# Patch embedding, masked-head attention, gated attention unit and top-2 expert routing

A Trainium2 kernel in raw Bass, and a series of changes to it. Each change is traced through the code, then its result is given.

The kernel runs in two blocks: `front_and_back` embeds patches, applies attention and a gated attention unit and picks two experts per token, and `experts` sends the token rows through a shared network and through the chosen expert networks. `front_and_back` walks `G` groups of 512 tokens, with the first and last trips peeled off by `peeled`, and each group has four sub-tiles of 128 tokens. The tensor engine writes the eight PSUM banks, the scalar and vector engines move the results into SBUF, the gpsimd engine fills constants and computes the normalisation coefficients, and the sync engine issues the loads and stores. Tiles are plain SBUF tensors held open for the whole block, and each engine has its own instruction stream. Order comes from counting semaphores: a producer raises one with `then_inc`, and a consumer waits for a count computed from the group and sub-tile index.

## The kernel

This version passes the check below. Parts that the changes do not touch are left out, as marked.

~~~python
from contextlib import ExitStack
import concourse.bass as bass
from concourse import mybir
F32 = mybir.dt.float32
I32 = mybir.dt.int32
U32 = mybir.dt.uint32
ALU = mybir.AluOpType
ACT = mybir.ActivationFunctionType
AX = mybir.AxisListType
P = 128
B, CH, IMG, PATCH = 64, 3, 128, 16
EMB, HEADS = 192, 12
L = (IMG // PATCH) ** 2
T = B * L
HD = EMB // HEADS
PAIRS = HEADS // 2
GT = 512
G = T // GT
SUB = GT // P
NT = T // P
KP = CH * PATCH * PATCH // P
HC = EMB // 2
E_GAU, S_GAU = 384, 128
EC = E_GAU // P
NE, TOPK = 8, 2
HID = 4 * EMB
HK = HID // P
SLOTS = (T * TOPK) // P + NE - 1
ROW = EMB + 2
VH = HD + 1
EPS = 1e-5
WUV = 2 * E_GAU + 2 * S_GAU
def declare(nc):
    shapes = dict(
        patches=[G, P, KP, GT], w_conv=[P, KP, EMB], b_conv=[HC, 2], w_qkv=[HC + 1, 2, 3 * EMB],
        head_mask=[P, 2], w_o=[HC + 1, 2, EMB], w_uv=[HC + 1, 2, WUV], ln_gamma=[HC, 2], ln_beta=[HC, 2],
        qk_gain=[P, 2, 2], qk_shift=[P, 2, 2], rope=[P, 2, L], rel_bias=[P, P], w_gau=[P, EC, EMB],
        b_gau=[1, EMB], w_route=[HC, 2, NE], w1=[HC + 1, NE, 2, HID], w2=[P, NE, HK, EMB], b2=[1, NE * EMB],
        ws1=[HC + 1, 2, HID], ws2=[P, HK, EMB], bs2=[1, EMB], consts=[P, 2 * P + NE + SLOTS],
    )
    d = {k: nc.dram_tensor(k, s, F32, kind="ExternalInput").ap() for k, s in shapes.items()}
    d["pad_rows"] = nc.dram_tensor("pad_rows", [P, ROW], F32, kind="ExternalInput").ap()
    d["token_ids"] = nc.dram_tensor("token_ids", [P, NT], F32, kind="ExternalInput").ap()
    d["out"] = nc.dram_tensor("out", [T + P, EMB], F32, kind="ExternalOutput").ap()
    d["x3t"] = nc.dram_tensor("x3t", [G, HC, 2, GT], F32, kind="Internal").ap()
    d["slot_rows"] = nc.dram_tensor("slot_rows", [(SLOTS + 1) * P, ROW], F32, kind="Internal").ap()
    return d
def least(eng, sem, n):
    if not isinstance(n, int) or n > 0:
        eng.wait_ge(sem, n)
def apart(eng, passed):
    eng.sem_inc(passed, 1)
def build_program(nc, d):
    with ExitStack() as whole:
        def keep(name, shape, dt=F32):
            return whole.enter_context(nc.sbuf_tensor(name, shape, dt))
        psum = whole.enter_context(nc.psum_tensor("psum", [P, 8, 512], F32))
        h2_all = keep("h2_all", [P, NT, EMB])
        x3_all = keep("x3_all", [P, NT, ROW])
        top_all = keep("top_all", [P, NT, TOPK])
        idx_all = keep("idx_all", [P, NT, TOPK])
        consts = keep("consts_sb", [P, 2 * P + NE + SLOTS])
        ident = consts[:, 0:P]
        with ExitStack() as scope:
            front_and_back(nc, d, scope, psum, h2_all, x3_all, top_all, idx_all, consts, ident)
        with ExitStack() as scope:
            experts(nc, d, scope, psum, h2_all, x3_all, top_all, idx_all, consts, ident)
def front_and_back(nc, d, scope, psum, h2_all, x3_all, top_all, idx_all, consts, ident):
    def sb(name, shape, dt=F32):
        return scope.enter_context(nc.sbuf_tensor(name, shape, dt))
    def sem(name):
        return scope.enter_context(nc.semaphore(name))
    w_conv = sb("w_conv_sb", [P, KP, EMB])
    b_conv = sb("b_conv_sb", [HC, 2])
    w_qkv = sb("w_qkv_sb", [HC + 1, 2, 3 * EMB])
    head_mask = sb("head_mask_sb", [P, 2])
    w_o = sb("w_o_sb", [HC + 1, 2, EMB])
    w_uv = sb("w_uv_sb", [HC + 1, 2, WUV])
    gamma = sb("gamma_sb", [HC, 2])
    beta = sb("beta_sb", [HC, 2])
    qk_gain = sb("qk_gain_sb", [P, 2, 2])
    qk_shift = sb("qk_shift_sb", [P, 2, 2])
    rope = sb("rope_sb", [P, 2, L])
    rel_bias = sb("rel_bias_sb", [P, P])
    w_gau = sb("w_gau_sb", [P, EC, EMB])
    b_gau = sb("b_gau_sb", [P, EMB])
    w_route = sb("w_route_sb", [HC, 2, NE])
    rope_tab = sb("rope_tab", [P, 3, 2, L])
    minus_half = sb("minus_half", [P, SUB])
    eps = sb("eps", [P, SUB])
    one = sb("one", [P, SUB])
    minus_one = sb("minus_one", [P, SUB])
    patches = sb("patches_sb", [P, KP, GT])
    tok_t = sb("tok_t", [HC + 1, 2, GT])
    q_a = sb("q_a", [P, GT // L, 2, L])
    q_b = sb("q_b", [P, GT // L, 2, L])
    k_a = sb("k_a", [P, 4, GT])
    k_b = sb("k_b", [P, 2, GT])
    v_ones = sb("v_ones", [P, SUB, PAIRS, 2, 2 * VH])
    row_max = sb("row_max", [P, 2, 2, PAIRS])
    probs = sb("probs", [P, 2, PAIRS, 2, L])
    probs_t = sb("probs_t", [P, 2, PAIRS, P])
    inv_sum = sb("inv_sum", [P, 2, PAIRS, 2])
    att = sb("att", [P, 2, 2, PAIRS, HD])
    att_t = sb("att_t", [HC + 1, 2, 2, P])
    h1 = sb("h1", [P, SUB, EMB])
    stats1 = sb("stats1", [P, SUB, 6])
# ... lines 108 to 138 left out
    gau_done, x3_turned, route_done, fold_done = sem("gau_done"), sem("x3_turned"), sem("route_done"), sem("fold_done")
    const_ready, fold_ready = sem("const_ready"), sem("fold_ready")
    tok_ready = sem("tok_ready")
    qk_by_act, qk_by_dve = sem("qk_by_act"), sem("qk_by_dve")
    v_by_act, v_by_dve = sem("v_by_act"), sem("v_by_dve")
    max_ready, shifted, exp_done = sem("max_ready"), sem("shifted"), sem("exp_done")
    probs_t_act, probs_t_dve = sem("probs_t_act"), sem("probs_t_dve")
    inv_ready, att_ready, att_t_ready, h1_ready = sem("inv_ready"), sem("att_ready"), sem("att_t_ready"), sem("h1_ready")
    stat_step, var1_ready, coef_step, coef1_ready = sem("stat_step"), sem("var1_ready"), sem("coef_step"), sem("coef1_ready")
    xn_ready, h1_plus_act, h1_plus_ready = sem("xn_ready"), sem("h1_plus_act"), sem("h1_plus_ready")
    xn_t_ready, tanh_ready, silu_ready = sem("xn_t_ready"), sem("tanh_ready"), sem("silu_ready")
    rope_1_ready, rope_2_half, rope_2_ready, rope_ready = sem("rope_1_ready"), sem("rope_2_half"), sem("rope_2_ready"), sem("rope_ready")
    biased_ready, kern_ready, gated_ready = sem("biased_ready"), sem("kern_ready"), sem("gated_ready")
    h2_ready, var2_ready, coef2_ready, x3_ready, x3_t_ready = sem("h2_ready"), sem("var2_ready"), sem("coef2_ready"), sem("x3_ready"), sem("x3_t_ready")
    logits_read, best_step, routed = sem("logits_read"), sem("best_step"), sem("routed")
    dve_passed = sem("dve_passed")
    h2_kept, x3_kept, x3_t_kept = sem("h2_kept"), sem("x3_kept"), sem("x3_t_kept")
    weights = [
        (w_conv, d["w_conv"]), (b_conv, d["b_conv"]), (w_qkv, d["w_qkv"]), (head_mask, d["head_mask"]),
        (w_o, d["w_o"]), (w_uv, d["w_uv"]), (gamma, d["ln_gamma"]), (beta, d["ln_beta"]),
        (qk_gain, d["qk_gain"]), (qk_shift, d["qk_shift"]), (rope, d["rope"]), (rel_bias, d["rel_bias"]),
        (w_gau, d["w_gau"]), (w_route, d["w_route"]), (consts, d["consts"]),
    ]
    N_WEIGHTS = len(weights) + 1
    ALL_WEIGHTS = 16 * N_WEIGHTS
    N_FOLDS = 13
    N_CONST = 13
    def peeled(eng, first, both, last):
        first(0)
        with eng.Fori(1, G) as g:
            both(g)
        last(G - 1)
    def images(t):
        return t.rearrange("p (i n) -> p i n", n=L)
    def by_image(t):
        return t[:].rearrange("p q (i n) -> p q i n", n=L)
    def of_base(t):
        return t.rearrange("p (i n) -> p i n", n=L).unsqueeze(1).broadcast_to([P, 2, GT // L, L])
    def table(i):
        return rope_tab[:, i, :, :].unsqueeze(2).broadcast_to([P, 2, GT // L, L])
    def v_dest(half, i):
        t = v_ones[64 * i:64 * i + 64, 2 * half:2 * half + 2, :, i, :]
        return t.rearrange("p s a (h e) -> p (s a) h e", e=VH)[:, :, :, 0:HD]
    def v_src(half, i):
        t = psum[64 * i:64 * i + 64, half, 0:2 * EMB]
        return t.rearrange("p (a h e) -> p a h e", h=2, e=HD)
    def score_banks(s):
        return 2 * (s % 2)
    block = scope.enter_context(nc.Block())
    @block.sync
    def _(sp):
        sp.dma_start(patches[:], d["patches"][0]).then_inc(patches_in, 16)
        for tile, src in weights:
            sp.dma_start(tile[:], src).then_inc(weights_in, 16)
        sp.dma_start(b_gau[:], d["b_gau"].broadcast_to([P, EMB])).then_inc(weights_in, 16)
        sp.dma_start(d["slot_rows"].rearrange("(s p) w -> s p w", p=P),
                     d["pad_rows"].unsqueeze(0).broadcast_to([SLOTS + 1, P, ROW])).then_inc(pads_in, 16)
        sp.dma_start(x3_all[:, :, EMB + 1:EMB + 2], d["token_ids"].unsqueeze(2),
                     allow_slow_non_contiguous=True).then_inc(pads_in, 16)
        def load_patches(g):
            sp.wait_ge(conv_done, 2 * g)
            sp.dma_start(patches[:], d["patches"][bass.ds(g, 1)].rearrange("a p c t -> p (a c) t")).then_inc(patches_in, 16)
        def store(g):
            sp.wait_ge(h2_ready, 2 * g + 2)
            sp.dma_start(h2_all[:, bass.ds(SUB * g, SUB), :], h2[:]).then_inc(h2_kept, 16)
            sp.wait_ge(x3_ready, SUB * g + SUB)
            sp.dma_start(x3_all[:, bass.ds(SUB * g, SUB), 0:EMB], x3[:]).then_inc(x3_kept, 16)
            sp.wait_ge(x3_t_ready, 2 * g + 2)
            sp.dma_start(d["x3t"][bass.ds(g, 1)].rearrange("a p c t -> p (a c) t"), x3_t[:]).then_inc(x3_t_kept, 16)
        load_patches_next = load_patches
        def both(g):
            load_patches_next(g)
            store(g - 1)
        peeled(sp, lambda g: None, both, store)
        sp.wait_ge(pads_in, 32)
        sp.wait_ge(h2_kept, 16 * G)
        sp.wait_ge(x3_kept, 16 * G)
        sp.wait_ge(x3_t_kept, 16 * G)
    @block.gpsimd
    def _(pool):
        cleared = [q_b[:], k_a[:], k_b[:], v_ones[:]]
        ones = [tok_t[HC:HC + 1, 0, :], xn_t[HC:HC + 1, 0, :], att_t[HC:HC + 1, :, 0, :]]
        ones += [v_ones[64 * i:64 * i + 64, :, :, i, HD::VH] for i in range(2)]
        for n, tile in enumerate(cleared + ones):
            pool.memset(tile, 0.0 if n < len(cleared) else 1.0).then_inc(const_ready, 1)
            pool.wait_ge(const_ready, n + 1)
        for n, (tile, value) in enumerate(((minus_half, -0.5), (eps, EPS), (one, 1.0), (minus_one, -1.0))):
            pool.memset(tile[:], value).then_inc(const_ready, 1)
            pool.wait_ge(const_ready, len(cleared + ones) + n + 1)
        def coef1(g):
            pool.wait_ge(var1_ready, g + 1)
            if not isinstance(g, int) or g > 0:
                pool.wait_ge(xn_ready, SUB * g)
                pool.wait_ge(h1_plus_act, SUB * g)
            n = 7 * g
            def step(ins):
                nonlocal n
                n = n + 1
                ins.then_inc(coef_step, 1)
                pool.wait_ge(coef_step, n)
            mean, var = mean_var1[:, :, 0], mean_var1[:, :, 1]
            step(pool.tensor_tensor(coef[:, 1, :], coef[:, 0, :], minus_half[:], ALU.pow))
            step(pool.tensor_tensor(coef[:, 2, :], coef[:, 1, :], coef[:, 1, :], ALU.mult))
            step(pool.tensor_tensor(coef[:, 2, :], coef[:, 2, :], var, ALU.mult))
            step(pool.tensor_tensor(coef[:, 2, :], coef[:, 2, :], eps[:], ALU.add))
            step(pool.tensor_tensor(coef[:, 3, :], coef[:, 2, :], minus_half[:], ALU.pow))
            step(pool.tensor_tensor(coef[:, 4, :], mean, coef[:, 1, :], ALU.mult))
            step(pool.tensor_tensor(coef[:, 5, :], coef[:, 4, :], minus_one[:], ALU.mult))
            pool.tensor_tensor(coef[:, 6, :], coef[:, 1, :], one[:], ALU.add).then_inc(coef1_ready, 1)
            pool.tensor_tensor(coef[:, 7, :], coef[:, 1, :], coef[:, 3, :], ALU.mult).then_inc(coef1_ready, 1)
        def add_b_gau(g):
            pool.wait_ge(h1_plus_act, SUB * g + SUB)
            pool.tensor_tensor(h1_plus[:], h1_plus[:], b_gau[:].unsqueeze(1).broadcast_to([P, SUB, EMB]), ALU.add)\
                .then_inc(h1_plus_ready, 1)
        def rope_second(g):
            pool.wait_ge(silu_ready, 9 * g + 5)
            least(pool, rope_ready, g)
            pool.tensor_tensor(by_image(rope_2), of_base(base[:, 1, :]), table(1), ALU.mult).then_inc(rope_2_half, 1)
            pool.wait_ge(rope_2_half, g + 1)
            pool.tensor_tensor(by_image(rope_2), by_image(rope_2), table(2), ALU.add).then_inc(rope_2_ready, 1)
        def coef2_of(g):
            pool.wait_ge(var2_ready, g + 1)
            least(pool, x3_ready, SUB * g)
            pool.tensor_tensor(coef2[:, 1, :], coef2[:, 0, :], minus_half[:], ALU.pow).then_inc(coef2_ready, 1)
        def front(g):
            coef1(g)
            add_b_gau(g)
        def both(g):
            rope_second(g - 1)
            coef2_of(g - 1)
            coef1(g)
            add_b_gau(g)
        def back(g):
            rope_second(g)
            coef2_of(g)
        pool.wait_ge(weights_in, ALL_WEIGHTS)
        pool.wait_ge(fold_ready, N_FOLDS)
        peeled(pool, front, both, back)
    @block.scalar
    def _(act):
        def conv_out(g, j):
            act.wait_ge(conv_done, 2 * g + j + 1)
            least(act, v_done, 2 * g)
            act.activation(tok_t[0:HC, j, :], psum[0:HC, j, :], ACT.Identity, bias=b_conv[:, j:j + 1]).then_inc(tok_ready, 1)
        def qk_out(g):
            least(act, scores_done, SUB * g)
            act.wait_ge(qk_done, 3 * g + 1)
            for h in range(2):
                act.activation(q_a[:, :, h, :], images(psum[:, 2, :]), ACT.Copy, scale=head_mask[:, h:h + 1]).then_inc(qk_by_act, 1)
            act.wait_ge(qk_done, 3 * g + 2)
            for a in range(2):
                act.activation(k_b[32 * a:32 * a + 32, a, :], psum[64 + 32 * a:96 + 32 * a, 3, :], ACT.Copy).then_inc(qk_by_act, 1)
            act.wait_ge(qk_done, 3 * g + 3)
            act.activation(k_a[0:32, 0, :], psum[0:32, 4, :], ACT.Copy).then_inc(qk_by_act, 1)
        def v_out(g):
            least(act, pv_done, SUB * g)
            for half in range(2):
                act.wait_ge(v_done, 2 * g + half + 1)
                act.activation(v_dest(half, 0), v_src(half, 0), ACT.Copy).then_inc(v_by_act, 1)
        def exp(g, s):
            act.wait_ge(shifted, SUB * g + s + 1)
            x = probs[:, s % 2, :, :, :]
            act.activation(x, x, ACT.Exp).then_inc(exp_done, 1)
        def probs_t_out(g, s):
            act.wait_ge(probs_turned, SUB * g + s + 1)
            least(act, pv_done, SUB * g + s - 1)
            act.activation(probs_t[:, s % 2, 0:3, :], psum[:, score_banks(s), 0:384], ACT.Copy).then_inc(probs_t_act, 1)
        def att_t_out(g, s):
            act.wait_ge(att_turned, SUB * g + s + 1)
            least(act, proj_done, SUB * g + s - 1)
            act.activation(att_t[0:HC, s % 2, :, :].rearrange("p h (i q) -> p i h q", i=2),
                           psum[0:HC, 5, 0:2 * P].rearrange("p (i h q) -> p i h q", i=2, h=2), ACT.Copy)\
               .then_inc(att_t_ready, 1)
        def h1_out(g, s):
            act.wait_ge(proj_done, SUB * g + s + 1)
            least(act, xn_ready, SUB * g)
            least(act, h1_plus_act, SUB * g)
            act.activation(h1[:, s, :], psum[:, 4, 0:EMB], ACT.Copy).then_inc(h1_ready, 1)
        def residual(g):
            act.wait_ge(coef1_ready, 2 * g + 2)
            least(act, h2_ready, 2 * g)
            for s in range(SUB):
                act.activation(h1_plus[:, s, :], h1[:, s, :], ACT.Identity, scale=coef[:, 6, s:s + 1],
                               bias=coef[:, 5, s:s + 1]).then_inc(h1_plus_act, 1)
        def xn_t_out(g, j):
            act.wait_ge(xn_turned, 2 * g + j + 1)
            least(act, uv_done, 9 * g)
            act.activation(xn_t[0:HC, j, :], psum[0:HC, 6 + j, :], ACT.Copy).then_inc(xn_t_ready, 1)
        def tanh_of(g, k):
            bank, cols = (6 + k % 2, 512) if k < 5 else (6 + k % 2, E_GAU)
            act.wait_ge(uv_done, 9 * g + k + 1)
            if k >= 3:
                act.wait_ge(silu_ready, 9 * g + k - 2)
            act.activation(tanh[:, k % 3, 0:cols], psum[:, bank, 0:cols], ACT.Tanh, scale=0.5).then_inc(tanh_ready, 1)
        def x3_t_out(g, j):
            act.wait_ge(x3_turned, 2 * g + j + 1)
            least(act, route_done, g)
            least(act, x3_t_kept, 16 * g)
            act.activation(x3_t[:, j, :], psum[0:HC, 7 - j, :], ACT.Copy).then_inc(x3_t_ready, 1)
# ... lines 338 to 395 left out
        def back(g):
# ... lines 397 to 401 left out
            x3_t_out(g, 1)
        act.wait_ge(weights_in, ALL_WEIGHTS)
        act.wait_ge(const_ready, N_CONST)
        peeled(act, front, both, back)
    @block.tensor
    def _(pe):
        def mm(out, lhs, rhs, start, stop):
            return pe.matmul(out, lhs, rhs, start=start, stop=stop)
# ... lines 410 to 416 left out
        def two(out, lhs, rhs):
            mm(out, lhs(HC + 1, 0), rhs(HC + 1, 0), True, False)
            return mm(out, lhs(HC, 1), rhs(HC, 1), False, True)
        def qk(g, m):
# ... lines 421 to 426 left out
            two(psum[:, 2 + m, :], lambda k, j: w_qkv[0:k, j, P * m:P * m + P],
                lambda k, j: tok_t[0:k, j, :]).then_inc(qk_done, 1)
        def v(g, half):
            for s in range(2):
                m = two(psum[:, half, EMB * s:EMB * s + EMB],
                        lambda k, j: tok_t[0:k, j, P * (2 * half + s):P * (2 * half + s) + P],
                        lambda k, j: w_qkv[0:k, j, 2 * EMB:3 * EMB])
            m.then_inc(v_done, 1)
        def scores(g, s):
            pe.wait_ge(qk_by_act, 5 * g + 5)
            pe.wait_ge(qk_by_dve, 5 * g + 5)
            if s == 0:
                pe.wait_ge(v_by_act, 2 * g + 2)
# ... lines 440 to 449 left out
        def turn_probs(g, s):
            pe.wait_ge(exp_done, SUB * g + s + 1)
            for a in range(PAIRS):
                out = psum[:, score_banks(s) + a // 3, P * (a % 3):P * (a % 3) + P]
                m = pe.transpose(out, probs[:, s % 2, a].rearrange("p i k -> p (i k)"), ident)
            m.then_inc(probs_turned, 1)
# ... lines 456 to 470 left out
        def proj(g, s):
            pe.wait_ge(att_t_ready, SUB * g + s + 1)
            two(psum[:, 4, 0:EMB], lambda k, j: att_t[0:k, s % 2, j, :], lambda k, j: w_o[0:k, j, :]).then_inc(proj_done, 1)
        def turn_xn(g, j):
            pe.wait_ge(xn_ready, SUB * g + SUB)
# ... lines 476 to 604 left out
        def back(g):
# ... lines 606 to 616 left out
            route(g)
        pe.wait_ge(weights_in, ALL_WEIGHTS)
        pe.wait_ge(const_ready, N_CONST)
        for n in range(2):
            for j in range(2):
# ... lines 622 to 626 left out
    def _(dve):
        def fold(ins, n):
            ins.then_inc(fold_ready, 1)
            dve.wait_ge(fold_ready, n)
        def prepare():
            dve.wait_ge(fold_done, 1)
            fold(dve.tensor_tensor(w_uv[HC:HC + 1, 0, :].rearrange("p (a b) -> p a b", a=2), psum[0:1, 6:8, :],
                                   w_uv[HC:HC + 1, 0, :].rearrange("p (a b) -> p a b", a=2), ALU.add), 1)
            fold(dve.tensor_scalar(w_uv[0:HC, 0, :], w_uv[0:HC, 0, :], gamma[:, 0:1], None, ALU.mult), 2)
            fold(dve.tensor_scalar(w_uv[0:HC, 1, :], w_uv[0:HC, 1, :], gamma[:, 1:2], None, ALU.mult), 3)
            for q in range(2):
                fold(dve.tensor_scalar(rope_tab[:, 0, q, :], rope[:, 0, :], qk_gain[:, q, 0:1], 0.5, ALU.mult, ALU.mult), 5 * q + 4)
                fold(dve.tensor_scalar(rope_tab[:, 1, q, :], rope[:, 1, :], qk_gain[:, q, 1:2], 0.5, ALU.mult, ALU.mult), 5 * q + 5)
                fold(dve.tensor_scalar(rope_tab[:, 2, q, :], rope[:, 0, :], qk_shift[:, q, 0:1], None, ALU.mult), 5 * q + 6)
                fold(dve.tensor_scalar(biased[:, q, 0:L], rope[:, 1, :], qk_shift[:, q, 1:2], None, ALU.mult), 5 * q + 7)
                fold(dve.tensor_tensor(rope_tab[:, 2, q, :], rope_tab[:, 2, q, :], biased[:, q, 0:L], ALU.add), 5 * q + 8)
        def qk_out(g):
            least(dve, scores_done, SUB * g)
            dve.wait_ge(qk_done, 3 * g + 2)
            for h in range(2):
                dve.tensor_scalar(q_b[0:64, :, h, :], images(psum[0:64, 3, :]), head_mask[0:64, h:h + 1], None, ALU.mult).then_inc(qk_by_dve, 1)
            dve.wait_ge(qk_done, 3 * g + 3)
            for a in range(1, 4):
                dve.tensor_copy(k_a[32 * a:32 * a + 32, a, :], psum[32 * a:32 * a + 32, 4, :]).then_inc(qk_by_dve, 1)
        def v_out(g):
            least(dve, pv_done, SUB * g)
            for half in range(2):
                dve.wait_ge(v_done, 2 * g + half + 1)
                dve.tensor_copy(v_dest(half, 1), v_src(half, 1)).then_inc(v_by_dve, 1)
        def shift(g, s):
            dve.wait_ge(scores_done, SUB * g + s + 1)
            x = psum[:, score_banks(s):score_banks(s) + 2, 0:PAIRS * L].rearrange("p i (a k) -> p i a k", k=L)
# ... lines 659 to 664 left out
        def probs_t_out(g, s):
            dve.wait_ge(probs_turned, SUB * g + s + 1)
            least(dve, pv_done, SUB * g + s - 1)
            dve.tensor_copy(probs_t[:, s % 2, 3:6, :].rearrange("p a q -> p (a q)"), psum[:, score_banks(s) + 1, 0:384]).then_inc(probs_t_dve, 1)
        def normalise(g, s):
# ... lines 670 to 672 left out
            for h in range(2):
                r = slice(64 * h, 64 * h + 64)
                dve.reciprocal(inv_sum[r, s % 2, :, :], o[r, :, :, VH * h + HD]).then_inc(inv_ready, 1)
            dve.wait_ge(inv_ready, 2 * (SUB * g + s + 1))
            for h in range(2):
                r = slice(64 * h, 64 * h + 64)
                dve.tensor_tensor(att[r, s % 2, :, :, :].rearrange("p i a e -> p a i e"), o[r, :, :, VH * h:VH * h + HD],
                                  inv_sum[r, s % 2, :, :].unsqueeze(3).broadcast_to([64, PAIRS, 2, HD]), ALU.mult)\
                   .then_inc(att_ready, 1)
        def moments1(g, s):
            dve.wait_ge(h1_ready, SUB * g + s + 1)
            if s == 0 and (not isinstance(g, int) or g > 0):
                dve.wait_ge(coef1_ready, 2 * g)
            dve.bn_stats(stats1[:, s, :], h1[:, s, :]).then_inc(stat_step, 1)
        def moments1_end(g, stat_base):
            dve.wait_ge(stat_step, stat_base + 4)
            apart(dve, dve_passed)
            for s in range(SUB):
                ins = dve.bn_aggr(mean_var1[:, s, :], stats1[:, s, :]).then_inc(stat_step, 1)
            dve.wait_ge(stat_step, stat_base + 8)
            dve.tensor_scalar(coef[:, 0, :], mean_var1[:, :, 1], EPS, None, ALU.add).then_inc(var1_ready, 1)
        def xn_out(g):
            dve.wait_ge(coef1_ready, 2 * g + 2)
            least(dve, xn_turned, 2 * g)
            for s in range(SUB):
                dve.tensor_scalar(xn[:, s, :], h1[:, s, :], mean_var1[:, s, 0:1], coef[:, 7, s:s + 1],
                                  ALU.subtract, ALU.mult).then_inc(xn_ready, 1)
        def silu(g, k):
            bank, cols = (6 + k % 2, 512) if k < 5 else (6 + k % 2, E_GAU)
            dve.wait_ge(tanh_ready, 9 * g + k + 1)
            if k == 4:
# ... lines 704 to 709 left out
        def rope_first(g):
            dve.wait_ge(silu_ready, 9 * g + 4)
            dve.tensor_tensor(by_image(rope_1), of_base(base[:, 0, :]), table(0), ALU.mult).then_inc(rope_1_ready, 1)
        def rope_out(g):
            dve.wait_ge(rope_1_ready, g + 1)
            dve.wait_ge(rope_2_ready, g + 1)
            least(dve, gqk_done, g)
            dve.tensor_tensor(qk_t[:], rope_1[:], rope_2[:], ALU.add).then_inc(rope_ready, 1)
        def kern_out(g):
            dve.wait_ge(gqk_done, g + 1)
            least(dve, kv_done, EC * g)
            dve.scalar_tensor_tensor(biased[:], psum[:, 7, :].rearrange("p (s n) -> p s n", n=P), 1.0 / L,
                                     rel_bias[:].unsqueeze(1).broadcast_to([P, SUB, P]), ALU.mult, ALU.add).then_inc(biased_ready, 1)
            dve.wait_ge(biased_ready, g + 1)
            dve.scalar_tensor_tensor(kern[:], biased[:], 0.0, biased[:], ALU.max, ALU.mult).then_inc(kern_ready, 1)
        def gate_out(g, c):
            dve.wait_ge(kv_done, EC * g + c + 1)
            least(dve, gau_done, 2 * g)
            dve.scalar_tensor_tensor(gated[:, c, :], u_t[:, c, :], 0.25, psum[:, 6 + c % 2, :], ALU.mult, ALU.mult)\
               .then_inc(gated_ready, 1)
        def h2_out(g, half):
# ... lines 731 to 733 left out
            s = slice(2 * half, 2 * half + 2)
            dve.tensor_tensor(h2[:, s, :], psum[:, 7 - half, 0:2 * EMB].rearrange("p (s e) -> p s e", e=EMB),
                              h1_plus[:, s, :], ALU.add).then_inc(h2_ready, 1)
        def moments2(g, stat_base):
            dve.wait_ge(h2_ready, 2 * g + 2)
            least(dve, coef2_ready, g)
            for s in range(SUB):
                dve.bn_stats(stats2[:, s, :], h2[:, s, :]).then_inc(stat_step, 1)
            dve.wait_ge(stat_step, stat_base + 4)
            apart(dve, dve_passed)
            for s in range(SUB):
                dve.bn_aggr(mean_var2[:, s, :], stats2[:, s, :]).then_inc(stat_step, 1)
            dve.wait_ge(stat_step, stat_base + 8)
            dve.tensor_scalar(coef2[:, 0, :], mean_var2[:, :, 1], EPS, None, ALU.add).then_inc(var2_ready, 1)
        def x3_out(g):
            dve.wait_ge(coef2_ready, g + 1)
            least(dve, x3_kept, 16 * g)
            least(dve, x3_turned, 2 * g)
            for s in range(SUB):
                dve.tensor_scalar(x3[:, s, :], h2[:, s, :], mean_var2[:, s, 0:1], coef2[:, 1, s:s + 1],
                                  ALU.subtract, ALU.mult).then_inc(x3_ready, 1)
        def choose(g):
            n = 9 * g
            dve.wait_ge(route_done, g + 1)
            dve.tensor_copy(logits[:], psum[:, 7, 0:SUB * NE].rearrange("p (s e) -> p s e", e=NE)).then_inc(logits_read, 1)
            dve.wait_ge(logits_read, g + 1)
            apart(dve, dve_passed)
            for s in range(SUB):
                dve.max(best[:, s, :], logits[:, s, :]).then_inc(best_step, 1)
            dve.wait_ge(best_step, 8 * g + 4)
            apart(dve, dve_passed)
            for s in range(SUB):
                dve.max_index(best_at[:, s, :], best[:, s, :], logits[:, s, :]).then_inc(best_step, 1)
            dve.wait_ge(best_step, 8 * g + 8)
            dve.tensor_copy(top_all[:, bass.ds(SUB * g, SUB), :], best[:, :, 0:TOPK]).then_inc(routed, 1)
            dve.tensor_copy(idx_all[:, bass.ds(SUB * g, SUB), :], best_at[:, :, 0:TOPK]).then_inc(routed, 1)
        def front(g):
            qk_out(g)
            v_out(g)
            shift(g, 0)
# ... lines 774 to 830 left out
        def back(g):
# ... lines 832 to 845 left out
            choose(g)
        dve.wait_ge(weights_in, ALL_WEIGHTS)
        dve.wait_ge(const_ready, N_CONST)
        prepare()
        peeled(dve, front, both, back)
        dve.wait_ge(routed, 2 * G)
def experts(nc, d, scope, psum, h2_all, x3_all, top_all, idx_all, consts, ident):
    def sb(name, shape, dt=F32):
        return scope.enter_context(nc.sbuf_tensor(name, shape, dt))
    def sem(name):
        return scope.enter_context(nc.semaphore(name))
# ... lines 857 to 896 left out
    ones_ready, mask_ready, ranks_done, route_step = sem("ones_ready"), sem("mask_ready"), sem("ranks_done"), sem("route_step")
    gap_ready, gap_exp, table_ready = sem("gap_ready"), sem("gap_exp"), sem("table_ready")
    rows_ready, gate_set, dispatched = sem("rows_ready"), sem("gate_set"), sem("dispatched")
    meta_in = sem("meta_in")
    x_slot_in = [sem("x_slot_in0"), sem("x_slot_in1")]
    x_turned, x_t_ready = sem("x_turned"), sem("x_t_ready")
    h_done, h_by_act, h_by_dve = sem("h_done"), sem("h_by_act"), sem("h_by_dve")
    h_turned, h_t_by_act, h_t_by_dve = sem("h_turned"), sem("h_t_by_act"), sem("h_t_by_dve")
    y_done, y_plain_ready, y_ready = sem("y_done"), sem("y_plain_ready"), sem("y_ready")
    tokens_ready, added, pool_passed = sem("tokens_ready"), sem("added"), sem("pool_passed")
    HALF = HID // 2
    def groups(eng, body):
        body(0)
        with eng.Fori(1, G) as g:
            body(g)
    def slots(eng, step):
        step(1, 1, 0)
        step(2, 0, 1)
        with eng.Fori(1, (SLOTS - 1) // 2) as i:
            step(2 * i + 1, 1, i)
            step(2 * i + 2, 0, i + 1)
    block = scope.enter_context(nc.Block())
    @block.sync
    def _(sp):
        sp.dma_start(x3_t[0:HC], d["x3t"][0]).then_inc(x3t_in, 16)
        sp.dma_start(ws1[:], d["ws1"]).then_inc(shared_in, 16)
        sp.dma_start(ws2[:], d["ws2"]).then_inc(shared_in, 16)
        sp.dma_start(bs2[:], d["bs2"].broadcast_to([P, EMB])).then_inc(shared_in, 16)
        sp.dma_start(w1[:], d["w1"]).then_inc(experts_in, 16)
        sp.dma_start(w2[:], d["w2"]).then_inc(experts_in, 16)
        sp.dma_start(b2[:].rearrange("p e n -> p (e n)"), d["b2"].broadcast_to([P, NE * EMB])).then_inc(experts_in, 16)
        with sp.Fori(1, G) as g:
            sp.wait_ge(hs_done, HK * g)
            sp.dma_start(x3_t[0:HC], d["x3t"][bass.ds(g, 1)].rearrange("a p c t -> p (a c) t")).then_inc(x3t_in, 16)
            sp.wait_ge(shared_ready, SUB * g)
            sp.dma_start(d["out"][bass.ds(GT * (g - 1), GT), :].rearrange("(s p) e -> p s e", p=P),
                         h2_all[:, bass.ds(SUB * (g - 1), SUB), :]).then_inc(out_stored, 16)
        sp.wait_ge(shared_ready, SUB * G)
        sp.dma_start(d["out"][GT * (G - 1):GT * G, :].rearrange("(s p) e -> p s e", p=P),
                     h2_all[:, SUB * (G - 1):SUB * G, :]).then_inc(out_stored, 16)
        sp.wait_ge(dispatched, 16 * TOPK * NT)
        def load(s, par):
            sp.dma_start(x_slot[:, par, :], d["slot_rows"][bass.ds(P * s, P), 0:EMB]).then_inc(x_slot_in[par], 16)
        load(0, 0)
        load(1, 1)
        sp.dma_start(meta[:], d["slot_rows"][0:SLOTS * P, EMB:ROW].rearrange("(s p) w -> p s w", p=P),
                     allow_slow_non_contiguous=True).then_inc(meta_in, 16)
        with sp.Fori(0, (SLOTS - 1) // 2) as i:
            sp.wait_ge(x_turned, 2 * i + 1)
            load(2 * i + 2, 0)
            sp.wait_ge(x_turned, 2 * i + 2)
            load(2 * i + 3, 1)
        sp.wait_ge(out_stored, 16 * G)
    @block.gpsimd
    def _(pool):
        for n, tile in enumerate((ones[:], x3_t[HC:HC + 1, 0, :], x_slot_t[HC:HC + 1, :, 0, :])):
            pool.memset(tile, 1.0).then_inc(ones_ready, 1)
            pool.wait_ge(ones_ready, n + 1)
        pool.wait_ge(rows_ready, 1)
        for k in range(TOPK):
            pool.wait_ge(gate_set, k + 1)
            for t in range(NT):
                pool.indirect_dma_start(out=d["slot_rows"], out_offset=bass.IndirectOffsetOnAxis(ap=rows[:, k, t:t + 1], axis=0),
                                        in_=x3_all[:, t, :], in_offset=None).then_inc(dispatched, 16)
        pool.wait_ge(out_stored, 16 * G)
        pool.wait_ge(meta_in, 16)
        def add_rows(s, par, half):
            least(pool, added, 16 * s)
            apart(pool, pool_passed)
            pool.tensor_copy(tokens[:, par:par + 1], meta[:, bass.ds(s, 1), 1].bitcast(U32)).then_inc(tokens_ready, 1)
            pool.wait_ge(tokens_ready, s + 1)
            pool.wait_ge(y_ready, s + 1)
            apart(pool, pool_passed)
            pool.indirect_dma_start(out=d["out"], out_offset=bass.IndirectOffsetOnAxis(ap=tokens[:, par:par + 1], axis=0),
                                    in_=y_gated[:, par, :], in_offset=None, compute_op=ALU.add).then_inc(added, 16)
        add_rows(0, 0, 0)
        slots(pool, add_rows)
        pool.wait_ge(added, 16 * SLOTS)
    @block.scalar
    def _(act):
        def hs_out(g):
            least(act, ys_done, SUB * g)
            for c in range(0, HK, 2):
                act.wait_ge(hs_done, HK * g + c + 1)
                act.activation(hs_t[:, c, :], psum[:, c % 3, :], ACT.Relu).then_inc(hs_by_act, 1)
        act.wait_ge(gap_ready, 1)
        act.activation(gate[:, 2, :], gap[:], ACT.Exp).then_inc(gap_exp, 1)
        groups(act, hs_out)
        def x_t_out(s, par):
            act.wait_ge(x_turned, s + 1)
            least(act, h_done, s - 1)
            act.activation(x_slot_t[0:HC, par, :, :].rearrange("p j t -> p (j t)"), psum[0:HC, 0, 0:2 * P], ACT.Copy).then_inc(x_t_ready, 1)
        def h_out(s, par):
            act.wait_ge(h_done, s + 1)
            least(act, h_turned, s - 1)
            act.activation(h_slot[:, par, 0:HALF], psum[:, 1, 0:HALF], ACT.Relu).then_inc(h_by_act, 1)
        def h_t_out(s, par):
            act.wait_ge(h_turned, s + 1)
            least(act, y_done, s - 1)
            act.activation(h_slot_t[:, par, 0:3, :].rearrange("p c t -> p (c t)"), psum[:, 3, 0:HALF], ACT.Copy).then_inc(h_t_by_act, 1)
        def y_out(s, par):
            act.wait_ge(y_plain_ready, s + 1)
            least(act, added, 16 * (s - 1))
            act.activation(y_gated[:, par, :], y_plain[:, par, :], ACT.Copy, scale=meta[:, bass.ds(s, 1), 0]).then_inc(y_ready, 1)
        def step(s, par, half):
            h_out(s, par)
            y_out(s - 1, 1 - par)
            x_t_out(s + 1, 1 - par)
            h_t_out(s, par)
        act.wait_ge(ones_ready, 3)
        act.wait_ge(meta_in, 16)
        x_t_out(0, 0)
        h_out(0, 0)
        x_t_out(1, 1)
        h_t_out(0, 0)
        slots(act, step)
        y_out(SLOTS - 1, 0)
    @block.tensor
    def _(pe):
        def two(out, lhs, rhs):
            pe.matmul(out, lhs(HC + 1, 0), rhs(HC + 1, 0), start=True, stop=False)
            return pe.matmul(out, lhs(HC, 1), rhs(HC, 1), start=False, stop=True)
        def hs(g):
            pe.wait_ge(x3t_in, 16 * (g + 1))
            for c in range(HK):
# ... lines 1022 to 1025 left out
                else:
                    pe.wait_ge(hs_by_dve if c == 4 else hs_by_act, 3 * g + (2 if c == 5 else 1))
                two(psum[:, c % 3, :], lambda k, j: ws1[0:k, j, P * c:P * c + P], lambda k, j: x3_t[0:k, j, :]).then_inc(hs_done, 1)
        def ys_of(g):
# ... lines 1030 to 1037 left out
        def shared(g):
            hs(g)
            ys_of(g)
# ... lines 1041 to 1045 left out
        pe.matmul(psum[:, 6, 0:NT * NE], tri, flat, start=True, stop=True)
        pe.matmul(psum[:, 7, 0:NT * NE], ones[:], flat, start=True, stop=True).then_inc(ranks_done, 1)
        ys_of(0)
        with pe.Fori(1, G) as g:
            shared(g)
        def expert(s):
            return pe.value_load(slot_expert[0:1, bass.ds(s, 1)], min_val=0, max_val=NE - 1)
# ... lines 1053 to 1076 left out
        def y(s, par, e):
# ... lines 1078 to 1083 left out
            m.then_inc(y_done, 1)
        def step(s, par, half):
            before, now = expert(s - 1), expert(s)
            h(s, par, now)
            y(s - 1, 1 - par, before)
            turn_x(s + 1, 1 - par, half + par)
            turn_h(s, par)
# ... lines 1091 to 1100 left out
    def _(dve):
        steps = [0]
        def link(ins):
            steps[0] += 1
            ins.then_inc(route_step, 1)
            dve.wait_ge(route_step, steps[0])
        def by_token(x):
            return x.unsqueeze(1).broadcast_to([P, NT, NE])
        dve.tensor_tensor(gap[:], top_all[:, :, 1], top_all[:, :, 0], ALU.subtract).then_inc(gap_ready, 1)
        for k in range(TOPK):
            link(dve.tensor_tensor(chosen[:, k], by_token(experts_iota), idx_all[:, :, k].unsqueeze(2).broadcast_to([P, NT, NE]),
                                   ALU.is_equal))
        dve.tensor_tensor(mask[:], chosen[:, 0], chosen[:, 1], ALU.add).then_inc(mask_ready, 1)
        dve.wait_ge(gap_exp, 1)
        link(dve.tensor_scalar(gap[:], gate[:, 2, :], 1.0, None, ALU.add))
# ... lines 1116 to 1118 left out
        def hs_out(g):
            least(dve, ys_done, SUB * g)
            for c in range(1, HK, 2):
                dve.wait_ge(hs_done, HK * g + c + 1)
                dve.tensor_scalar(hs_t[:, c, :], psum[:, c % 3, :], 0.0, None, ALU.max).then_inc(hs_by_dve, 1)
        def ys_out(g):
            for s in range(SUB):
                dve.wait_ge(ys_done, SUB * g + s + 1)
                dve.tensor_tensor(ys[:, s % 2, :], psum[:, 3 + s % 2, 0:EMB], bs2[:], ALU.add).then_inc(ys_step, 1)
                dve.wait_ge(ys_step, SUB * g + s + 1)
                row = h2_all[:, bass.ds(SUB * g + s, 1), :].rearrange("p a e -> p (a e)")
                dve.scalar_tensor_tensor(row, ys[:, s % 2, :], 0.1 * TOPK, row, ALU.mult, ALU.add).then_inc(shared_ready, 1)
        dve.wait_ge(shared_in, 48)
        hs_out(0)
# ... lines 1133 to 1160 left out
        link(dve.tensor_reduce(slot_expert_f[:], past[:], AX.X, ALU.add))
        dve.tensor_scalar(slot_expert[:], slot_expert_f[:], float(NE - 1), None, ALU.min).then_inc(table_ready, 1)
        ys_out(0)
        with dve.Fori(1, G) as g:
# ... lines 1165 to 1168 left out
        def h_out(s, par):
            dve.wait_ge(h_done, s + 1)
            least(dve, h_turned, s - 1)
            dve.tensor_scalar(h_slot[:, par, HALF:], psum[:, 2, 0:HALF], 0.0, None, ALU.max).then_inc(h_by_dve, 1)
        def h_t_out(s, par):
            dve.wait_ge(h_turned, s + 1)
            least(dve, y_done, s - 1)
            dve.tensor_copy(h_slot_t[:, par, 3:6, :].rearrange("p c t -> p (c t)"), psum[:, 4, 0:HALF]).then_inc(h_t_by_dve, 1)
        def y_out(s, par):
            e = dve.value_load(slot_expert[0:1, bass.ds(s, 1)], min_val=0, max_val=NE - 1)
            dve.wait_ge(y_done, s + 1)
            least(dve, y_ready, s - 1)
            dve.tensor_tensor(y_plain[:, par, :], psum[:, 5 + par, 0:EMB],
                              b2[:, bass.ds(e, 1), :].rearrange("p a n -> p (a n)"), ALU.add).then_inc(y_plain_ready, 1)
        def step(s, par, half):
            h_out(s, par)
            y_out(s - 1, 1 - par)
            h_t_out(s, par)
# ... lines 1187 to 1192 left out
def lay_out(x):
    import numpy as np
    a = {k: np.asarray(v) for k, v in x.items()}
    def halves(w, bias=None):
        n = w.shape[1]
        t = np.zeros((HC + 1, 2, n), w.dtype)
# ... lines 1199 to 1228 left out
    consts = np.concatenate([
        np.eye(P), np.triu(np.ones((P, P)), 1), np.tile(np.arange(NE), (P, 1)), np.tile(P * np.arange(SLOTS), (P, 1)),
# ... lines 1231 to 1254 left out
~~~

## The check

Each version is built for the chip and then run in the instruction-level simulator with its race detector on. The run must end, and the outputs must be finite and agree with the reference within bounds. A version can fail by a data race (a PSUM bank conflict among them), a semaphore race, a deadlock, NaN or inf, wrong values, a read of memory that it has not written, or a refusal by the build. The simulator fills memory that was never written with NaN and refuses most reads of bytes that still belong to an earlier tile.

## Change 1, to the kernel above

~~~diff
--- before.py
+++ after.py
@@ -642,11 +642,13 @@
                 fold(dve.tensor_tensor(rope_tab[:, 2, q, :], rope_tab[:, 2, q, :], biased[:, q, 0:L], ALU.add), 5 * q + 8)
         def qk_out(g):
             least(dve, scores_done, SUB * g)
+            dve.wait_ge(qk_done, 3 * g + 1)
+            dve.tensor_scalar(q_a[:, :, 1, :], images(psum[:, 2, :]), head_mask[:, 1:2], None, ALU.mult).then_inc(qk_by_dve, 1)
             dve.wait_ge(qk_done, 3 * g + 2)
-            for h in range(2):
-                dve.tensor_scalar(q_b[0:64, :, h, :], images(psum[0:64, 3, :]), head_mask[0:64, h:h + 1], None, ALU.mult).then_inc(qk_by_dve, 1)
+            dve.tensor_scalar(q_b[0:64, :, 1, :], images(psum[0:64, 3, :]), head_mask[0:64, 1:2], None, ALU.mult).then_inc(qk_by_dve, 1)
+            dve.tensor_copy(k_b[32:64, 1, :], psum[96:128, 3, :]).then_inc(qk_by_dve, 1)
             dve.wait_ge(qk_done, 3 * g + 3)
-            for a in range(1, 4):
+            for a in range(2, 4):
                 dve.tensor_copy(k_a[32 * a:32 * a + 32, a, :], psum[32 * a:32 * a + 32, 4, :]).then_inc(qk_by_dve, 1)
         def v_out(g):
             least(dve, pv_done, SUB * g)
~~~

The change rewrites the vector engine's `qk_out` to write half 1 of `q_a`, half 1 of `q_b`, `k_b[32:64, 1, :]` and two blocks of `k_a`. Two things are to be checked: whether every block of `q_b` and `k_a` that `scores` needs still receives its projected values, and whether each region of `q_a` and `k_b` has a single writer between ordered reads.

The removed loops filled half 0 of `q_b` and `k_a[32:64, 1, :]`. The new lines write half 1 of `q_b` and blocks 2 and 3 of `k_a`, and the scalar engine's `qk_out` writes block 0 of `k_a` only. The dropped blocks keep the zeros of the gpsimd memsets. The increments are 1 + 1 + 1 + 2, so `pe.wait_ge(qk_by_dve, 5 * g + 5)` still passes. This is a wrong-value fault, visible only when outputs are compared.

`q_a[:, :, 1, :]` and `k_b[32:64, 1, :]` now have two writers. Their sources matter earlier. The scalar engine reads `psum[:, 2, :]` after `act.wait_ge(qk_done, 3 * g + 1)`, and the new vector instruction reads the same bank, partitions 0 to 127, after the same count.

In group 0 that count releases both engines, and no wait stands between them. The Trainium skill's PSUM page rules out two engines on one bank and quadrant together, reads included. The scalar read for half 0 already collides, before either double write.

Verdict: it fails with a data race.

Result: the version failed with a data race.

~~~text
PsumBankConflict: PSUM bank conflict (core 0): Activation READ(psum) and the earlier DVE READ(psum) both use PSUM bank 2, partitions 0-31, and nothing orders them: the earlier instruction is DVE instruction #14 and engine Activation is only synchronized with DVE instructions through #13. Two engines may not access one 2048-byte PSUM bank within the same 32-partition quadrant at the same time, reads included and whether or not their bytes overlap (here partitions 0-127 on DVE and 0-127 on Activation): the bank is one single-ported RAM per partition and the hardware does not arbitrate. On trn2 the NEFF runs to completion and NRT reports TRAINIUM_NC_ERROR_TYPE_PSUM_COLLISION (NRT_EXEC_COMPLETED_WITH_ERR, code 1004), a colliding read can return corrupted data and a colliding Activation or DVE write is mostly dropped; measured for every pairing of a PE write, an Activation read or write and a DVE read or write in one block, clean across quadrants and across banks. Order the two with a semaphore wait, or put them on different banks. (neuron-cc's scheduler fences such pairs, in a pass concourse does not run; Tile serializes the accesses to each PSUM bank.)
[cut]
~~~

## Change 2, to the kernel above

~~~diff
--- before.py
+++ after.py
@@ -162,7 +162,7 @@
     N_WEIGHTS = len(weights) + 1
     ALL_WEIGHTS = 16 * N_WEIGHTS
     N_FOLDS = 13
-    N_CONST = 13
+    N_CONST = 10
     def peeled(eng, first, both, last):
         first(0)
         with eng.Fori(1, G) as g:
@@ -222,9 +222,8 @@
         for n, tile in enumerate(cleared + ones):
             pool.memset(tile, 0.0 if n < len(cleared) else 1.0).then_inc(const_ready, 1)
             pool.wait_ge(const_ready, n + 1)
-        for n, (tile, value) in enumerate(((minus_half, -0.5), (eps, EPS), (one, 1.0), (minus_one, -1.0))):
-            pool.memset(tile[:], value).then_inc(const_ready, 1)
-            pool.wait_ge(const_ready, len(cleared + ones) + n + 1)
+        pool.memset(minus_half[:], -0.5).then_inc(const_ready, 1)
+        pool.wait_ge(const_ready, N_CONST)
         def coef1(g):
             pool.wait_ge(var1_ready, g + 1)
             if not isinstance(g, int) or g > 0:
@@ -240,11 +239,11 @@
             step(pool.tensor_tensor(coef[:, 1, :], coef[:, 0, :], minus_half[:], ALU.pow))
             step(pool.tensor_tensor(coef[:, 2, :], coef[:, 1, :], coef[:, 1, :], ALU.mult))
             step(pool.tensor_tensor(coef[:, 2, :], coef[:, 2, :], var, ALU.mult))
-            step(pool.tensor_tensor(coef[:, 2, :], coef[:, 2, :], eps[:], ALU.add))
+            step(pool.tensor_scalar(coef[:, 2, :], coef[:, 2, :], EPS, None, ALU.add))
             step(pool.tensor_tensor(coef[:, 3, :], coef[:, 2, :], minus_half[:], ALU.pow))
             step(pool.tensor_tensor(coef[:, 4, :], mean, coef[:, 1, :], ALU.mult))
-            step(pool.tensor_tensor(coef[:, 5, :], coef[:, 4, :], minus_one[:], ALU.mult))
-            pool.tensor_tensor(coef[:, 6, :], coef[:, 1, :], one[:], ALU.add).then_inc(coef1_ready, 1)
+            step(pool.tensor_scalar(coef[:, 5, :], coef[:, 4, :], -1.0, None, ALU.mult))
+            pool.tensor_scalar(coef[:, 6, :], coef[:, 1, :], 1.0, None, ALU.add).then_inc(coef1_ready, 1)
             pool.tensor_tensor(coef[:, 7, :], coef[:, 1, :], coef[:, 3, :], ALU.mult).then_inc(coef1_ready, 1)
         def add_b_gau(g):
             pool.wait_ge(h1_plus_act, SUB * g + SUB)
~~~

The change gives three steps of `coef1` immediate operands through `tensor_scalar`, drops the memsets of `eps`, `one` and `minus_one`, and sets `N_CONST` to 10. Two things are to be checked: whether `const_ready` reaches exactly the count that every waiter on `N_CONST` needs, and whether no instruction still reads `eps`, `one` or `minus_one`.

`cleared` holds four tiles and `ones` five, so the loop raises `const_ready` to 9, with `pool.wait_ge(const_ready, n + 1)` after each memset. The memset of `minus_half` adds the tenth increment, and `pool.wait_ge(const_ready, N_CONST)` waits for 10. The scalar, tensor and vector engines wait on the same `N_CONST`. Ten increments meet ten awaited, and each memset is issued only after the one before it has completed.

In `coef1`, `eps[:]`, `minus_one[:]` and `one[:]` were the second operands of three instructions. Those now take `EPS`, `-1.0` and `1.0` as immediates and write the same entries 2, 5 and 6 of `coef`. The two `ALU.pow` steps and `coef2_of` read `minus_half`, which is still filled and waited for. The three tiles stay declared but have no reader there.

Two of the new instructions remain inside `step` and the third still raises `coef1_ready`. `coef_step` therefore gains seven per group and `coef1_ready` two, as `n = 7 * g` and the waits on `2 * g + 2` require.

Verdict: it passes the check.

Result: the version passed the check.

## Change 3, on top of change 2

~~~diff
--- before.py
+++ after.py
@@ -48,8 +48,8 @@
 def least(eng, sem, n):
     if not isinstance(n, int) or n > 0:
         eng.wait_ge(sem, n)
-def apart(eng, passed):
-    eng.sem_inc(passed, 1)
+def apart(eng, sem, n):
+    eng.wait_ge(sem, n)
 def build_program(nc, d):
     with ExitStack() as whole:
         def keep(name, shape, dt=F32):
@@ -87,9 +87,6 @@
     w_route = sb("w_route_sb", [HC, 2, NE])
     rope_tab = sb("rope_tab", [P, 3, 2, L])
     minus_half = sb("minus_half", [P, SUB])
-    eps = sb("eps", [P, SUB])
-    one = sb("one", [P, SUB])
-    minus_one = sb("minus_one", [P, SUB])
     patches = sb("patches_sb", [P, KP, GT])
     tok_t = sb("tok_t", [HC + 1, 2, GT])
     q_a = sb("q_a", [P, GT // L, 2, L])
@@ -151,7 +148,6 @@
     biased_ready, kern_ready, gated_ready = sem("biased_ready"), sem("kern_ready"), sem("gated_ready")
     h2_ready, var2_ready, coef2_ready, x3_ready, x3_t_ready = sem("h2_ready"), sem("var2_ready"), sem("coef2_ready"), sem("x3_ready"), sem("x3_t_ready")
     logits_read, best_step, routed = sem("logits_read"), sem("best_step"), sem("routed")
-    dve_passed = sem("dve_passed")
     h2_kept, x3_kept, x3_t_kept = sem("h2_kept"), sem("x3_kept"), sem("x3_t_kept")
     weights = [
         (w_conv, d["w_conv"]), (b_conv, d["b_conv"]), (w_qkv, d["w_qkv"]), (head_mask, d["head_mask"]),
@@ -685,7 +681,7 @@
             dve.bn_stats(stats1[:, s, :], h1[:, s, :]).then_inc(stat_step, 1)
         def moments1_end(g, stat_base):
             dve.wait_ge(stat_step, stat_base + 4)
-            apart(dve, dve_passed)
+            apart(dve, weights_in, ALL_WEIGHTS)
             for s in range(SUB):
                 ins = dve.bn_aggr(mean_var1[:, s, :], stats1[:, s, :]).then_inc(stat_step, 1)
             dve.wait_ge(stat_step, stat_base + 8)
@@ -739,7 +735,6 @@
             for s in range(SUB):
                 dve.bn_stats(stats2[:, s, :], h2[:, s, :]).then_inc(stat_step, 1)
             dve.wait_ge(stat_step, stat_base + 4)
-            apart(dve, dve_passed)
             for s in range(SUB):
                 dve.bn_aggr(mean_var2[:, s, :], stats2[:, s, :]).then_inc(stat_step, 1)
             dve.wait_ge(stat_step, stat_base + 8)
@@ -756,11 +751,10 @@
             dve.wait_ge(route_done, g + 1)
             dve.tensor_copy(logits[:], psum[:, 7, 0:SUB * NE].rearrange("p (s e) -> p s e", e=NE)).then_inc(logits_read, 1)
             dve.wait_ge(logits_read, g + 1)
-            apart(dve, dve_passed)
             for s in range(SUB):
                 dve.max(best[:, s, :], logits[:, s, :]).then_inc(best_step, 1)
             dve.wait_ge(best_step, 8 * g + 4)
-            apart(dve, dve_passed)
+            apart(dve, weights_in, ALL_WEIGHTS)
             for s in range(SUB):
                 dve.max_index(best_at[:, s, :], best[:, s, :], logits[:, s, :]).then_inc(best_step, 1)
             dve.wait_ge(best_step, 8 * g + 8)
@@ -902,7 +896,7 @@
     h_done, h_by_act, h_by_dve = sem("h_done"), sem("h_by_act"), sem("h_by_dve")
     h_turned, h_t_by_act, h_t_by_dve = sem("h_turned"), sem("h_t_by_act"), sem("h_t_by_dve")
     y_done, y_plain_ready, y_ready = sem("y_done"), sem("y_plain_ready"), sem("y_ready")
-    tokens_ready, added, pool_passed = sem("tokens_ready"), sem("added"), sem("pool_passed")
+    tokens_ready, added = sem("tokens_ready"), sem("added")
     HALF = HID // 2
     def groups(eng, body):
         body(0)
@@ -961,11 +955,11 @@
         pool.wait_ge(meta_in, 16)
         def add_rows(s, par, half):
             least(pool, added, 16 * s)
-            apart(pool, pool_passed)
+            apart(pool, meta_in, 16)
             pool.tensor_copy(tokens[:, par:par + 1], meta[:, bass.ds(s, 1), 1].bitcast(U32)).then_inc(tokens_ready, 1)
             pool.wait_ge(tokens_ready, s + 1)
             pool.wait_ge(y_ready, s + 1)
-            apart(pool, pool_passed)
+            apart(pool, meta_in, 16)
             pool.indirect_dma_start(out=d["out"], out_offset=bass.IndirectOffsetOnAxis(ap=tokens[:, par:par + 1], axis=0),
                                     in_=y_gated[:, par, :], in_offset=None, compute_op=ALU.add).then_inc(added, 16)
         add_rows(0, 0, 0)
~~~

The change turns `apart` into a wait on a given semaphore, removes two of its calls, and deletes `dve_passed`, `pool_passed` and three constant tiles. Two things are to be checked: whether `weights_in` and `meta_in` have reached the awaited values wherever `apart` remains, and whether `bn_aggr` in `moments2` and `max` in `choose` are ordered after their inputs by `stat_step` and `logits_read`.

`weights` has 15 entries and the `b_gau` load makes 16, so `weights_in` reaches 16 * 16 = 256, which is `ALL_WEIGHTS`. The vector engine already waits for 256 ahead of `prepare()`. The calls left in `moments1_end` and `choose` repeat a wait that has passed, and `wait_ge` lowers no count. On gpsimd, `pool.wait_ge(meta_in, 16)` stands before `add_rows(0, 0, 0)`, so both calls in `add_rows` also pass at once.

In `moments2` four `bn_stats` each raise `stat_step` on completion, and `dve.wait_ge(stat_step, stat_base + 4)` stands directly before `bn_aggr`. In `choose` the `tensor_copy` into `logits` raises `logits_read` once a group, and `dve.wait_ge(logits_read, g + 1)` stands before `dve.max`. The removed calls only raised `dve_passed`, so the ordering of `stats2` and `logits` stays with these waits.

Of the six `apart` calls, four now name `weights_in` or `meta_in` and two are gone. The version it starts from already took the uses of the three deleted tiles out of `coef1` and the memsets.

Verdict: it passes the check.

Result: the version passed the check.

## Change 4, on top of change 3

~~~diff
--- before.py
+++ after.py
@@ -87,6 +87,9 @@
     w_route = sb("w_route_sb", [HC, 2, NE])
     rope_tab = sb("rope_tab", [P, 3, 2, L])
     minus_half = sb("minus_half", [P, SUB])
+    eps = sb("eps", [P, SUB])
+    one = sb("one", [P, SUB])
+    minus_one = sb("minus_one", [P, SUB])
     patches = sb("patches_sb", [P, KP, GT])
     tok_t = sb("tok_t", [HC + 1, 2, GT])
     q_a = sb("q_a", [P, GT // L, 2, L])
@@ -158,7 +161,7 @@
     N_WEIGHTS = len(weights) + 1
     ALL_WEIGHTS = 16 * N_WEIGHTS
     N_FOLDS = 13
-    N_CONST = 10
+    N_CONST = 9
     def peeled(eng, first, both, last):
         first(0)
         with eng.Fori(1, G) as g:
@@ -218,8 +221,9 @@
         for n, tile in enumerate(cleared + ones):
             pool.memset(tile, 0.0 if n < len(cleared) else 1.0).then_inc(const_ready, 1)
             pool.wait_ge(const_ready, n + 1)
-        pool.memset(minus_half[:], -0.5).then_inc(const_ready, 1)
-        pool.wait_ge(const_ready, N_CONST)
+        for n, (tile, value) in enumerate(((minus_half, -0.5), (eps, EPS), (one, 1.0), (minus_one, -1.0))):
+            pool.memset(tile[:], value).then_inc(const_ready, 1)
+            pool.wait_ge(const_ready, len(cleared + ones) + n + 1)
         def coef1(g):
             pool.wait_ge(var1_ready, g + 1)
             if not isinstance(g, int) or g > 0:
@@ -735,6 +739,7 @@
             for s in range(SUB):
                 dve.bn_stats(stats2[:, s, :], h2[:, s, :]).then_inc(stat_step, 1)
             dve.wait_ge(stat_step, stat_base + 4)
+            apart(dve, weights_in, ALL_WEIGHTS)
             for s in range(SUB):
                 dve.bn_aggr(mean_var2[:, s, :], stats2[:, s, :]).then_inc(stat_step, 1)
             dve.wait_ge(stat_step, stat_base + 8)
@@ -751,6 +756,7 @@
             dve.wait_ge(route_done, g + 1)
             dve.tensor_copy(logits[:], psum[:, 7, 0:SUB * NE].rearrange("p (s e) -> p s e", e=NE)).then_inc(logits_read, 1)
             dve.wait_ge(logits_read, g + 1)
+            apart(dve, weights_in, ALL_WEIGHTS)
             for s in range(SUB):
                 dve.max(best[:, s, :], logits[:, s, :]).then_inc(best_step, 1)
             dve.wait_ge(best_step, 8 * g + 4)
~~~

The change restores the tiles `eps`, `one` and `minus_one` with their memsets, sets `N_CONST` to 9, and adds `apart` calls in `moments2` and `choose`. Two things are to be checked: whether the first nine increments of `const_ready` cover every constant that the other engines read, and whether the memset of `minus_half` is waited for before `coef1` reads it.

The first loop issues nine memsets: `q_b`, `k_a`, `k_b`, `v_ones`, the ones rows of `tok_t`, `xn_t` and `att_t`, and the two ones columns of `v_ones`. Each is followed by `pool.wait_ge(const_ready, n + 1)`, so a count of 9 means that all nine have landed. The scalar, tensor and vector engines wait for `N_CONST`, now 9. Of the tiles filled after that point, `coef1` and `coef2_of` read `minus_half` alone, both on gpsimd, and the vector engine's own additions take `EPS` as an immediate.

`minus_half` is entry 0 of the second loop. Its memset is the tenth increment, and the wait that follows asks for 9 + 0 + 1 = 10 before `eps` is even issued. The other three bring the count and the waits to 11, 12 and 13. `coef1` stands after all of them on the same queue, so its read of `minus_half` follows a wait on that memset's completion.

The added `apart` calls wait for `weights_in` at 256, which the vector engine has already passed ahead of `prepare()`.

Verdict: it passes the check.

Result: the version passed the check.

## Change 5, on top of change 2

This one passes the check and is taken as given; a later change starts from it.

~~~diff
--- before.py
+++ after.py
@@ -87,9 +87,6 @@
     w_route = sb("w_route_sb", [HC, 2, NE])
     rope_tab = sb("rope_tab", [P, 3, 2, L])
     minus_half = sb("minus_half", [P, SUB])
-    eps = sb("eps", [P, SUB])
-    one = sb("one", [P, SUB])
-    minus_one = sb("minus_one", [P, SUB])
     patches = sb("patches_sb", [P, KP, GT])
     tok_t = sb("tok_t", [HC + 1, 2, GT])
     q_a = sb("q_a", [P, GT // L, 2, L])
~~~

## Change 6, on top of change 3

~~~diff
--- before.py
+++ after.py
@@ -158,7 +158,7 @@
     N_WEIGHTS = len(weights) + 1
     ALL_WEIGHTS = 16 * N_WEIGHTS
     N_FOLDS = 13
-    N_CONST = 10
+    N_CONST = 9
     def peeled(eng, first, both, last):
         first(0)
         with eng.Fori(1, G) as g:
@@ -735,6 +735,7 @@
             for s in range(SUB):
                 dve.bn_stats(stats2[:, s, :], h2[:, s, :]).then_inc(stat_step, 1)
             dve.wait_ge(stat_step, stat_base + 4)
+            apart(dve, weights_in, ALL_WEIGHTS)
             for s in range(SUB):
                 dve.bn_aggr(mean_var2[:, s, :], stats2[:, s, :]).then_inc(stat_step, 1)
             dve.wait_ge(stat_step, stat_base + 8)
@@ -751,6 +752,7 @@
             dve.wait_ge(route_done, g + 1)
             dve.tensor_copy(logits[:], psum[:, 7, 0:SUB * NE].rearrange("p (s e) -> p s e", e=NE)).then_inc(logits_read, 1)
             dve.wait_ge(logits_read, g + 1)
+            apart(dve, weights_in, ALL_WEIGHTS)
             for s in range(SUB):
                 dve.max(best[:, s, :], logits[:, s, :]).then_inc(best_step, 1)
             dve.wait_ge(best_step, 8 * g + 4)
~~~

The change sets `N_CONST` to 9 and adds `apart` calls on `weights_in` in `moments2` and `choose`. Two things are to be checked: whether the nine increments that release the other engines cover every constant they read, and whether the reads of `minus_half` in `coef1` and `coef2_of` are ordered after its memset by a wait on that memset's completion.

The gpsimd loop raises `const_ready` nine times: `q_b`, `k_a`, `k_b`, `v_ones`, three ones rows and two ones columns of `v_ones`. Each memset is waited for, so 9 means that all of these are complete. The scalar, tensor and vector engines need those tiles, and waiting for 9 covers them. The added `apart` calls wait for 256 on `weights_in`, already passed ahead of `prepare()`.

The memset of `minus_half` is the tenth increment. The line behind it is `pool.wait_ge(const_ready, N_CONST)`, now 9, a value the loop's last wait has already seen. It returns while the tenth memset may still be open. gpsimd next waits for `weights_in`, `fold_ready` and `var1_ready`, none of which the memset raises, and the first step of `coef1(0)` reads `minus_half[:]`.

That read has no completion wait behind it, which the race detector refuses. By the skill's GPSIMD page core k serves partitions 16k to 16k+15 of every instruction, so each core reads only partitions it wrote itself; the page's stale read across cores does not arise, but the check asks for the wait all the same.

Verdict: it fails with a data race.

Result: the version failed with a data race.

~~~text
RaceCondition: Single-core race (core 0)
READ(minus_half) without proper synchronization with prior op WRITE(minus_half) which is Pool instruction #14, but this READ is only synchronized with Pool instructions through #13.
Prior Instruction I-148 :  PL Memset wait:S[const_ready]>=9 out=[dt.float32@minus_half_set:[[4, 128], [1, 4]]] mode=Const constant=3204448256  update:S[const_ready]++1
Current Instruction I-153 :  PL TensorTensor wait:S[var1_ready]>=1 out=[dt.float32@coef_set+4:[[32, 128], [1, 4]]] in=[dt.float32@coef_set:[[32, 128], [1, 4]], dt.float32@minus_half_set:[[4, 128], [1, 4]]] op=AluOpType.pow  update:S[coef_step]++1
~~~

## Change 7, to the kernel above

~~~diff
--- before.py
+++ after.py
@@ -240,11 +240,11 @@
             step(pool.tensor_tensor(coef[:, 1, :], coef[:, 0, :], minus_half[:], ALU.pow))
             step(pool.tensor_tensor(coef[:, 2, :], coef[:, 1, :], coef[:, 1, :], ALU.mult))
             step(pool.tensor_tensor(coef[:, 2, :], coef[:, 2, :], var, ALU.mult))
-            step(pool.tensor_tensor(coef[:, 2, :], coef[:, 2, :], eps[:], ALU.add))
+            step(pool.tensor_scalar(coef[:, 2, :], coef[:, 2, :], EPS, None, ALU.add))
             step(pool.tensor_tensor(coef[:, 3, :], coef[:, 2, :], minus_half[:], ALU.pow))
             step(pool.tensor_tensor(coef[:, 4, :], mean, coef[:, 1, :], ALU.mult))
-            step(pool.tensor_tensor(coef[:, 5, :], coef[:, 4, :], minus_one[:], ALU.mult))
-            pool.tensor_tensor(coef[:, 6, :], coef[:, 1, :], one[:], ALU.add).then_inc(coef1_ready, 1)
+            step(pool.tensor_scalar(coef[:, 5, :], coef[:, 4, :], -1.0, None, ALU.mult))
+            pool.tensor_scalar(coef[:, 6, :], coef[:, 1, :], 1.0, None, ALU.add).then_inc(coef1_ready, 1)
             pool.tensor_tensor(coef[:, 7, :], coef[:, 1, :], coef[:, 3, :], ALU.mult).then_inc(coef1_ready, 1)
         def add_b_gau(g):
             pool.wait_ge(h1_plus_act, SUB * g + SUB)
~~~

The change replaces three `tensor_tensor` steps of `coef1`, which read `eps`, `minus_one` and `one`, by `tensor_scalar` steps with immediate values. Two things are to be checked: whether each `tensor_scalar` yields the same entries of `coef` as the step it replaces, and whether `coef_step` and `coef1_ready` still advance by seven and two per group.

The memsets fill `eps` with `EPS`, `minus_one` with `-1.0` and `one` with `1.0` in every element. The replaced steps therefore combined each entry of `coef` with one constant. The new `tensor_scalar` instructions apply the same `ALU.add` or `ALU.mult` with the same value as an immediate, and they write the same slices: `coef[:, 2, :]`, `coef[:, 5, :]` and `coef[:, 6, :]`. Their inputs, entries 2, 4 and 1, come from steps that `pool.wait_ge(coef_step, n)` has already waited for.

`coef1` wraps seven instructions in `step`: two `ALU.pow`, four `ALU.mult` and one `ALU.add`. The two replaced ones stay inside it, so `coef_step` gains 7 a group, which matches `n = 7 * g`. The last two instructions write entries 6 and 7 and raise `coef1_ready` by one each, so `residual` and `xn_out` still get `2 * g + 2`.

The constant memsets are untouched: 4 + 5 + 4 increments reach `N_CONST = 13`. The three tiles are still written, now without a reader in `coef1`.

Verdict: it passes the check.

Result: the version passed the check.

## Change 8, to the kernel above

~~~diff
--- before.py
+++ after.py
@@ -740,7 +740,6 @@
             for s in range(SUB):
                 dve.bn_stats(stats2[:, s, :], h2[:, s, :]).then_inc(stat_step, 1)
             dve.wait_ge(stat_step, stat_base + 4)
-            apart(dve, dve_passed)
             for s in range(SUB):
                 dve.bn_aggr(mean_var2[:, s, :], stats2[:, s, :]).then_inc(stat_step, 1)
             dve.wait_ge(stat_step, stat_base + 8)
@@ -757,7 +756,6 @@
             dve.wait_ge(route_done, g + 1)
             dve.tensor_copy(logits[:], psum[:, 7, 0:SUB * NE].rearrange("p (s e) -> p s e", e=NE)).then_inc(logits_read, 1)
             dve.wait_ge(logits_read, g + 1)
-            apart(dve, dve_passed)
             for s in range(SUB):
                 dve.max(best[:, s, :], logits[:, s, :]).then_inc(best_step, 1)
             dve.wait_ge(best_step, 8 * g + 4)
~~~

The change removes the `apart` calls before `bn_aggr` in `moments2` and before `max` in `choose`. Two things are to be checked: whether the waits on `stat_step` and `logits_read` alone order those instructions after the writes of `stats2` and `logits`, and whether no wait anywhere depends on the count of `dve_passed`.

In `moments2` four `bn_stats` write `stats2` and raise `stat_step` on completion, and `dve.wait_ge(stat_step, stat_base + 4)` stands directly before the `bn_aggr` loop. In `choose` the `tensor_copy` writes `logits` and raises `logits_read`, one per group, and `dve.wait_ge(logits_read, g + 1)` stands directly before `dve.max`. The removed call was `eng.sem_inc(passed, 1)`, an increment that waits for nothing. No printed wait names `dve_passed`, so the calls gave no order to lose. Both reads remain behind the completion of their writes.

`dve_passed` is declared once and passed to four `apart` calls, each raising it by 1. The calls in `moments1_end` and before `max_index` remain, so it gains 2 a group instead of 4. The waits in the two edited functions name `h2_ready`, `coef2_ready`, `stat_step`, `route_done`, `logits_read` and `best_step`. The increments of these semaphores are unchanged, with `best_step` still gaining 8 a group, so each wait finds its count.

Verdict: it passes the check.

Result: the version passed the check.

## Change 9, on top of change 5

~~~diff
--- before.py
+++ after.py
@@ -159,7 +159,7 @@
     N_WEIGHTS = len(weights) + 1
     ALL_WEIGHTS = 16 * N_WEIGHTS
     N_FOLDS = 13
-    N_CONST = 10
+    N_CONST = 13
     def peeled(eng, first, both, last):
         first(0)
         with eng.Fori(1, G) as g:
~~~

The change sets `N_CONST` from 10 to 13 and leaves the memsets as they are. Two things are to be checked: whether the increments of `const_ready` add up to the value that the gpsimd engine awaits after filling `minus_half`, and whether the scalar, tensor and vector engines can pass their own waits on `N_CONST`.

`cleared` has 4 tiles and `ones` has 5, so the loop raises `const_ready` to 9, and the memset of `minus_half` raises it to 10. Behind that memset stands `pool.wait_ge(const_ready, N_CONST)`, which now asks for 13. The ten memsets that feed the count are all above this line on the same queue. The count rests at 10, three short, and gpsimd blocks on a semaphore that its own finished memsets raise.

The scalar, tensor and vector engines pass their wait for `weights_in` and then meet their own wait for `const_ready` at `N_CONST`, before `peeled`, before the first tensor work and before `prepare()`. All three need 13 and see 10.

The circle closes from there. The vector engine never reaches `prepare()`, so `fold_ready` stays at 0, and it never reaches `h2_out`, so `h2_ready` stays at 0. The sync engine needs `conv_done` at 2 in `load_patches(1)`, which waits on the held tensor engine, and then `h2_ready` at 2 in `store(0)`. Every engine is held, and no issued instruction remains that could raise `const_ready`.

Verdict: it deadlocks.

Result: the version deadlocked.

~~~text
DeadlockException: Deadlock detected!
simulate(): machine quiescent with 21 timeline(s) still parked — deadlock:
  The program has branches, so an instruction said to be still to come may never run.
  Core 0: ACT is stuck at I-249 (EventSemaphore, just before kernel.py:278): const_ready (Sem119) is 10 and must be >= 13. Everything found on this core that adds to it has run; PL I-148 (Memset, kernel.py:222) is the last in program order.
  Core 0: PE is stuck at I-523 (Matmult, kernel.py:405): const_ready (Sem119) is 10 and must be >= 13. Everything found on this core that adds to it has run; PL I-148 (Memset, kernel.py:222) is the last in program order.
[cut]
~~~
